# A change to a kernel

A Trainium2 kernel in Tile. Each change is traced through the code before it is run; then its result is given, and at the end why.

## The reference

~~~python
import numpy as np
import jax
import jax.numpy as jnp
def _softmax(x, axis=-1):
    return jax.nn.softmax(x, axis=axis)
def _gelu(x):
    return jax.nn.gelu(x, approximate=True)
def _silu(x):
    return jax.nn.silu(x)
def _sigmoid(x):
    return jax.nn.sigmoid(x)
def _layernorm(x, axis=-1, eps=1e-05):
    m = jnp.mean(x, axis=axis, keepdims=True)
    v = jnp.var(x, axis=axis, keepdims=True)
    return (x - m) / jnp.sqrt(v + eps)
def _scatter_add(tgt, idx, src, axis=0):
    return tgt.at[idx].add(src)
def _segment_sum(src, seg, n):
    return jax.ops.segment_sum(src, seg, n)
kernel_name = 'mk_gnn_resnorm_d1_gnn_r16_4ca5b6'
def setup_inputs(seed: int=0):
    np.random.seed(seed)
    _w = jnp.asarray
    def _rec_inputs():
        import jax
        import jax.numpy as jnp
        _gk = jax.random.key(seed)
        x = -0.0002221 + 1 * jax.random.normal(jax.random.fold_in(_gk, 1), (3125, 768), jnp.float32)
        _s = jax.random.randint(jax.random.fold_in(_gk, 2), (25000,), 0, 3125, jnp.int32)
        _d = jax.random.randint(jax.random.fold_in(_gk, 3), (25000,), 0, 3125, jnp.int32)
        _loop = jnp.arange(3125, dtype=jnp.int32)
        src = jnp.concatenate([_s, _d, _loop])
        dst = jnp.concatenate([_d, _s, _loop])
        _o = jnp.argsort(dst, stable=True)
        src = src[_o]
        dst = dst[_o]
        edge_type_3 = jax.random.randint(jax.random.fold_in(_gk, 12), (53125,), 0, 3, jnp.int32)
        return (x, src, dst, edge_type_3)
    x, src, dst, edge_type_3 = _rec_inputs()
    def _L0_gnn_setup():
        import jax, jax.numpy as jnp
        import numpy as np
        NEG_SLOPE = 0.2
        EPS = 1e-16
        N_NODES = 2048
        N_EDGES = 10000
        DIM = 768
        HEADS1 = 4
        OUT1 = DIM // HEADS1
        HEADS2 = 1
        OUT2 = DIM
        N_REL = 3
        def rgat_conv(x, W, q, k, b, src, dst, etype, heads, out_ch, n_nodes):
            xr = jnp.einsum('nd,rdf->rnf', x, W)
            oi = xr[etype, dst]
            oj = xr[etype, src]
            qi = oi @ q
            kj = oj @ k
            alpha = jax.nn.leaky_relu(qi + kj, NEG_SLOPE)
            m = jax.ops.segment_max(alpha, dst, num_segments=n_nodes)
            e = jnp.exp(alpha - m[dst])
            z = jax.ops.segment_sum(e, dst, num_segments=n_nodes)
            a = e / (z[dst] + EPS)
            msg = (a[:, :, None] * oj.reshape(-1, heads, out_ch)).reshape(-1, heads * out_ch)
            out = jax.ops.segment_sum(msg, dst, num_segments=n_nodes)
            return out + b
        key = jax.random.key(seed)
        ks = jax.random.split(key, 12)
        s = 0.02
        return {'x': jax.random.normal(ks[0], (N_NODES, DIM), dtype=jnp.float32), 'edge_index': jax.random.randint(ks[1], (2, N_EDGES), 0, N_NODES, dtype=jnp.int64), 'edge_type': jax.random.randint(ks[2], (N_EDGES,), 0, N_REL, dtype=jnp.int64), 'W1': jax.random.normal(ks[3], (N_REL, DIM, HEADS1 * OUT1), dtype=jnp.float32) * s, 'q1': jax.random.normal(ks[4], (HEADS1 * OUT1, HEADS1), dtype=jnp.float32) * s, 'k1': jax.random.normal(ks[5], (HEADS1 * OUT1, HEADS1), dtype=jnp.float32) * s, 'b1': jnp.zeros((HEADS1 * OUT1,), dtype=jnp.float32), 'W2': jax.random.normal(ks[6], (N_REL, DIM, HEADS2 * OUT2), dtype=jnp.float32) * s, 'q2': jax.random.normal(ks[7], (HEADS2 * OUT2, HEADS2), dtype=jnp.float32) * s, 'k2': jax.random.normal(ks[8], (HEADS2 * OUT2, HEADS2), dtype=jnp.float32) * s, 'b2': jnp.zeros((HEADS2 * OUT2,), dtype=jnp.float32)}
    _L0_gnn_all = _L0_gnn_setup()
    _L0_gnn_in = {k: v for k, v in _L0_gnn_all.items() if k in ('W1', 'q1', 'k1', 'b1', 'W2', 'q2', 'k2', 'b2')}
    del _L0_gnn_all
    return {'x': x, 'src': src, 'dst': dst, 'edge_type_3': edge_type_3, 'L0_gnn_W1': _L0_gnn_in['W1'], 'L0_gnn_q1': _L0_gnn_in['q1'], 'L0_gnn_k1': _L0_gnn_in['k1'], 'L0_gnn_b1': _L0_gnn_in['b1'], 'L0_gnn_W2': _L0_gnn_in['W2'], 'L0_gnn_q2': _L0_gnn_in['q2'], 'L0_gnn_k2': _L0_gnn_in['k2'], 'L0_gnn_b2': _L0_gnn_in['b2']}
def reference(x, src, dst, edge_type_3, L0_gnn_W1, L0_gnn_q1, L0_gnn_k1, L0_gnn_b1, L0_gnn_W2, L0_gnn_q2, L0_gnn_k2, L0_gnn_b2):
    import jax
    import jax.numpy as jnp
    def _L0_gnn_ref(x, edge_index, edge_type, W1, q1, k1, b1, W2, q2, k2, b2):
        import jax, jax.numpy as jnp
        import numpy as np
        NEG_SLOPE = 0.2
        EPS = 1e-16
        N_NODES = 2048
        N_EDGES = 10000
        DIM = 768
        HEADS1 = 4
        OUT1 = DIM // HEADS1
        HEADS2 = 1
        OUT2 = DIM
        N_REL = 3
        def rgat_conv(x, W, q, k, b, src, dst, etype, heads, out_ch, n_nodes):
            xr = jnp.einsum('nd,rdf->rnf', x, W)
            oi = xr[etype, dst]
            oj = xr[etype, src]
            qi = oi @ q
            kj = oj @ k
            alpha = jax.nn.leaky_relu(qi + kj, NEG_SLOPE)
            m = jax.ops.segment_max(alpha, dst, num_segments=n_nodes)
            e = jnp.exp(alpha - m[dst])
            z = jax.ops.segment_sum(e, dst, num_segments=n_nodes)
            a = e / (z[dst] + EPS)
            msg = (a[:, :, None] * oj.reshape(-1, heads, out_ch)).reshape(-1, heads * out_ch)
            out = jax.ops.segment_sum(msg, dst, num_segments=n_nodes)
            return out + b
        src, dst = (edge_index[0], edge_index[1])
        n = x.shape[0]
        h = rgat_conv(x, W1, q1, k1, b1, src, dst, edge_type, HEADS1, OUT1, n)
        h = jax.nn.elu(h)
        out = rgat_conv(h, W2, q2, k2, b2, src, dst, edge_type, HEADS2, OUT2, n)
        return out
    edge_index = jnp.stack([src, dst])
    x = _layernorm(x + _L0_gnn_ref(x, edge_index, edge_type_3, L0_gnn_W1, L0_gnn_q1, L0_gnn_k1, L0_gnn_b1, L0_gnn_W2, L0_gnn_q2, L0_gnn_k2, L0_gnn_b2), axis=-1)
    return x
_drawn_inputs = setup_inputs
def setup_inputs(seed=0):
    import zlib
    import numpy as np
    out = dict(_drawn_inputs(seed))
    spreads = {'L0_gnn_b1': (0.0, 0.1), 'L0_gnn_b2': (0.0, 0.1)}
    factors = {'L0_gnn_W1': 2.93, 'L0_gnn_q1': 8.0, 'L0_gnn_k1': 8.0, 'L0_gnn_q2': 8.0, 'L0_gnn_k2': 8.0}
    for name, (base, spread) in spreads.items():
        noise = np.random.default_rng([zlib.crc32(name.encode()), seed]).standard_normal(out[name].shape)
        drawn = base * np.exp(spread * noise) if base else spread * noise
        out[name] = jnp.asarray(drawn.astype(out[name].dtype))
    for name, factor in factors.items():
        out[name] = (out[name] * factor).astype(out[name].dtype)
    return out
~~~

## The kernel

This version passes the check below. Parts that the changes do not touch are left out, as marked.

~~~python
from contextlib import ExitStack
import concourse.bass as bass
import concourse.tile as tile
from concourse import mybir
from concourse._compat import with_exitstack
from concourse.masks import make_identity
F32 = mybir.dt.float32
F32R = mybir.dt.float32r
F16 = mybir.dt.float16
BF = mybir.dt.bfloat16
I32 = mybir.dt.int32
AF = mybir.ActivationFunctionType
# ... lines 13 to 17 left out
P = 128
# ... lines 19 to 26 left out
SL = 17
# ... lines 28 to 31 left out
SHIFT = 40
WINDOW = ((0, 3), (0,), (0,), (0,), (0, 1), (0, 1), (1,), (1,), (1, 2), (1, 2), (2,), (2,), (2, 3), (2, 3), (3,), (3,),
          (3,))
ROUNDS = ((0, 8), (4, 12), (2, 6, 10, 15), (5, 13), (1, 9, 14), (3, 7, 11, 16))
# ... lines 36 to 50 left out
):
# ... lines 52 to 55 left out
    NB = (N + P - 1) // P
# ... lines 57 to 62 left out
    EP = 125
# ... lines 64 to 68 left out
    LL = FRONT + E + BACK
    NK = (NB - 1) * SL + SLF
    V, S, G, T = nc.vector, nc.scalar, nc.gpsimd, nc.tensor
    OOB = float(1 << 20)
    dram = ctx.enter_context(tc.tile_pool(name="fdram", bufs=1, space=DRAM))
    keep = ctx.enter_context(tc.tile_pool(name="keep", bufs=1))
    first_rows = {0: 0, 1: 1, 2: 2}
    ed_d = dram.tile([4, LL], F32, name="ed_d")
# ... lines 77 to 86 left out
    G.iota(row, pattern=[[1, P]], base=0, channel_multiplier=0, allow_small_or_imprecise_dtypes=True)
    col = keep.tile([P, 1], F32, name="fcol")
    G.iota(col, pattern=[[0, 1]], base=0, channel_multiplier=1, allow_small_or_imprecise_dtypes=True)
# ... lines 90 to 100 left out
    after = keep.tile([P, 1], F32, name="after")
    V.tensor_single_scalar(after, col, float(SHIFT), op=ALU.is_equal)
# ... lines 103 to 122 left out
    class Buffers:
        def __init__(self):
            w = [("W", i) for i in range(R * DT)]
            self.waiting = w[:10] + [("x", 0)] + w[10:] + [("x", b) for b in range(1, NB)]
            self.spare = list(range(6)) + [7]
            self.at = {}
        def __getitem__(self, key):
            t = share[self.at[key]]
# ... lines 131 to 134 left out
        def free(self, *key):
            self.spare.append(self.at.pop(key))
            self.go()
        def go(self):
            while self.waiting and self.spare:
                key = self.waiting.pop(0)
                self.at[key] = self.spare.pop(0)
# ... lines 142 to 144 left out
                elif kind == "x":
                    n = min(P, N - i * P)
                    nc.sync.dma_start(self[key][:n], x[i * P:i * P + n, :])
    def prepare(work, bank, wide, half):
# ... lines 149 to 168 left out
        store(ed_d[1], dB)
        G.dma_start(ed_d[:, :FRONT], front)
        n = BACK // FRONT
        G.dma_start(ed_d[:, FRONT + E:].rearrange("r (c k) -> r c k", c=n),
# ... lines 173 to 180 left out
        store(ed_d[0], rx)
        yield
        win = wide[:EP, :ET + P]
        c = ed_d[1:2, FRONT:FRONT + 1]
# ... lines 185 to 188 left out
        store(ed_d[2], tf)
# ... lines 190 to 209 left out
        store(ed_d[3], df)
# ... lines 211 to 225 left out
    def split_parts(work, pts, w, name="t"):
        parts = []
        for i, pt in enumerate(pts):
            H, L = (work.tile([P, 2, w if name != "t" else 2 * P], F32R, name=f"{name}{s}{i}",
                              bufs=2 if name == "t" else 1) for s in "HL")
            S.copy(H[:, :, :w], pt[:, :, :w])
# ... lines 232 to 242 left out
    def weights_kq(buf, work, psum, bank, kqr, wk, kqs, wH, wL, nodes, more):
# ... lines 244 to 248 left out
        def turn(m):
            raw = [buf["W", 2 * m + c] for c in range(2)]
            pts = transposes(psum, raw)
            for c in range(2):
# ... lines 253 to 255 left out
                S.copy(hi, raw[c])
# ... lines 257 to 259 left out
        def product(m, parts):
# ... lines 261 to 264 left out
            S.copy(sm[:16], pk[:16, :2 * P])
# ... lines 266 to 292 left out
    def nodes_kq(buf, pre, work, psum, bank, wk, kqs, wH, wL, qq, more, edges_ready):
# ... lines 294 to 304 left out
        def product(m, parts):
# ... lines 306 to 309 left out
            S.copy(sm[:48, :w], pk[:48])
            return sm
        def place(m, sm):
# ... lines 313 to 319 left out
            S.copy(g[:, :nb], pb[:, :48 * nb].rearrange("p (c k) -> p c k", c=nb))
# ... lines 321 to 329 left out
        def first(i):
# ... lines 331 to 346 left out
            S.copy(o.rearrange("p (h f) -> p h f", h=H1)[:, 2 * c:2 * c + 2, :F1],
# ... lines 348 to 365 left out
        for m in range(1, NCH + 2):
            if m >= NCH:
                place(m - 2, prod.pop(m - 2))
            elif m > 1:
# ... lines 370 to 378 left out
    def base(b):
        return SLF + (b - 1) * SL if b else 0
# ... lines 381 to 384 left out
    def rounds(b):
        return [[j for j in r if j < slots(b)] for r in ROUNDS]
    regs = {}
# ... lines 388 to 400 left out
    def start(b, into):
        if b == 0:
            return 0
        if b not in into:
            into[b] = nc.sync.value_load(starts[0:1, 0, b:b + 1], min_val=0, max_val=E)
        return into[b]
# ... lines 407 to 410 left out
    def at(t, rw, off, ap, s):
        c = t[rw:rw + 1, bass.ds(s + (FRONT + off), 1)]
        return bass.AP(tensor=c.tensor, offset=c.offset, ap=ap)
# ... lines 414 to 417 left out
    def c_load(work, b):
        r0 = start(b, regs)
        n = slots(b)
        nx = work.tile([P, 1], F32, name="nx", bufs=1)
        nc.sync.dma_start(nx, at(ed_d, 1, n * P, [[0, P], [1, 1]], r0))
        dw = work.tile([SL, P], F32, name="dw", bufs=1)
        nc.sync.dma_start(dw[:n], at(ed_d, 1, 0, [[P, n], [1, P]], r0))
        c_st[b] = nx, dw
    def a_load(pre, b):
        s = a_st[b] = {}
        r0 = start(b, regs)
        s["T"] = edge_rows[b % 2]
        nc.sync.dma_start(s["T"][:3 * (SL + 1)], at(ed_d, 0, -SHIFT, [[LL, 3], [P, SL + 1], [1, P]], r0))
    def a_load2(work, b):
        s = a_st[b]
        r0 = start(b, regs)
        s["sT"] = work.tile([P, CAP], BF, name="sT", bufs=2)
        nc.sync.dma_start(s["sT"][:, SHIFT:], at(dr_d, 0, 0, [[0, P], [1, CAP - SHIFT]], r0))
        nc.sync.dma_start(s["sT"][:, :SHIFT], at(dr_d, 0, slots(b) * P - SHIFT, [[0, P], [1, SHIFT]], r0))
        s["q"] = work.tile([P, H1 * R * 3], BF, name="q1", bufs=2)
        nc.sync.dma_start(s["q"], nodes(b, q1_d))
# ... lines 439 to 449 left out
    def segments(at, end, every):
        while at < end:
            n = min(end, (at // every + 1) * every) - at
            yield (*divmod(at, every), n)
            at += n
    def phase1(pre, work, psum, wH, wL, qq):
# ... lines 456 to 465 left out
        def a_window(b):
            s = st[b]
            s["f"] = work.tile([H1 * (SL + 1), 3 * P + 1], F32, name="w", bufs=2)
            nc.sync.dma_start(s["f"], at(ed_d, 3, -P - 1 - SHIFT, [[P, SL + 1], [0, H1], [1, 3 * P + 1]],
                                             start(b, regs)))
# ... lines 471 to 477 left out
        def a_index2(b):
            pT = st[b]["pi"]
            c = SL + 1
            p3 = pT[:SHIFT, :3 * c].rearrange("p (r k) -> p r k", r=3)
# ... lines 482 to 552 left out
        def a_alpha(b):
# ... lines 554 to 559 left out
            V.tensor_copy(s["al"][:SHIFT, slots(b) + 1, :], s["al"][:SHIFT, 1, :])
# ... lines 561 to 567 left out
        def a_scan(b):
# ... lines 569 to 576 left out
            S.activation(s["e"], s["e"], AF.Exp)
# ... lines 578 to 580 left out
        def a_put(b):
            p = st.pop(b)["pa"][:, 3 * P:3 * P + HS].rearrange("p (j h) -> p j h", h=H1)
            V.tensor_copy(pall[:, b], p[:, :SL])
            V.tensor_copy(pall[:SHIFT, b, 0, :], p[:SHIFT, slots(b)])
# ... lines 585 to 587 left out
        spare = {NB - 2: dict(name="kq2", bufs=1), NB - 1: dict(name="w2hl", bufs=1)}
        def d_turn(b):
            xr = xs.pop(b)
            xt[b] = work.tile([P, 2, DT, P], F32R, **spare.get(b, dict(name="xT", bufs=2)))
# ... lines 592 to 596 left out
        def d_split(b):
            xr, p3 = st.pop(("x", b))
            xT = xt[b].rearrange("p s (c t) n -> p s c (t n)", c=2)
            S.copy(xT[:, 0], p3)
# ... lines 601 to 629 left out
        def d_row(b, f, n, po):
            got = 0
            for r, at, m in segments(f, f + n, D):
                if at == 0:
# ... lines 634 to 639 left out
                for h, at_, k in segments(at, at + m, F1):
                    if at_ == 0 and k == F1 and h % 2 == 0 and at + m >= (h + 2) * F1:
                        S.copy(o.rearrange("p (h f) -> p h f", h=H1)[:, h:h + 2, :F1],
                               po[:, got:got + 2 * F1].rearrange("p (h f) -> p h f", h=2))
                    elif not (at_ == 0 and k == F1 and h % 2 and at <= (h - 1) * F1):
                        S.copy(o[:, h * CW + at_:h * CW + at_ + k], po[:, got:got + k])
                    got += k
                if b >= GB and r == R - 1 or at + m == D:
                    c = 0
                    if b >= GB and r == R - 1:
                        c = at // F1 * CW + at % F1
                    e = RW if at + m == D else c + m // F1 * CW + m % F1
# ... lines 652 to 664 left out
        def w_split(i):
# ... lines 666 to 668 left out
            S.copy(hl[:, 0, :], w)
# ... lines 670 to 696 left out
        def even_gather(done, m):
            while asked and done * NE >= COLS * STEPS * (base(asked[0][0]) + asked[0][1] + 8 - AHEAD):
# ... lines 699 to 703 left out
        def a_loads(b):
            a_load(pre, b)
        def c_loads(b):
            c_load(work, b)
        def a_loads2(b):
            a_load2(work, b)
# ... lines 710 to 712 left out
        NE = base(NB - LATE)
# ... lines 714 to 720 left out
        turn = [base(b) * STEPS // NE for b in range(NB - LATE)]
# ... lines 722 to 724 left out
        for b in range(1, NB):
            more = {1: 3, 2: 2}.get(b, 0)
            for d, f in chain:
# ... lines 728 to 732 left out
                elif b < NB - LATE:
# ... lines 734 to 743 left out
        for b in reversed(range(NB)):
            for d, f in steps:
# ... lines 746 to 749 left out
                elif d == -9:
# ... lines 751 to 762 left out
        for n in range(max(ev) + 1):
# ... lines 764 to 788 left out
            elif b == 2 + R * DT and i == 0:
# ... lines 790 to 800 left out
    def phase2(work, psum, wH, wL):
# ... lines 802 to 811 left out
        blk = {}
# ... lines 813 to 822 left out
        def l_load(b):
            t = work.tile([P, D], F32, name="y", bufs=1)[:HS]
            late["f"], late["e"] = t[:, :3 * P + 1], t[:, 3 * P + 1:4 * P + 1]
            nc.sync.dma_start(late["f"], at(ed_d, 3, -P - 1 - SHIFT, [[P, SL + 1], [0, H1], [1, 3 * P + 1]],
                                             start(b, regs)))
        def l_alpha(b):
# ... lines 829 to 831 left out
            V.tensor_copy(al[:SHIFT, SL + 1, :], al[:SHIFT, 1, :])
# ... lines 833 to 837 left out
        def l_scan(b):
# ... lines 839 to 845 left out
            S.activation(e, e, AF.Exp)
        def l_back(b):
            T.transpose(late["pa"][:, 3 * P:3 * P + HS], late["e"], ident[:HS, :HS])
        def l_put(b):
            p = late["pa"][:, 3 * P:3 * P + HS].rearrange("p (j h) -> p j h", h=H1)
            V.tensor_copy(pall[:, b], p[:, :SL])
            V.tensor_copy(pall[:SHIFT, b, 0, :], p[:SHIFT, SL])
# ... lines 853 to 868 left out
        def sums(k):
            b, j = in_turn(k)
            n = [i for i, r in enumerate(rounds(b)) if r[-1] == j]
            batch = [x for x in (BATCHES if b else [[m] for m in range(len(ROUNDS))]) if n and n[0] == x[-1]]
# ... lines 873 to 900 left out
        def e_x(b):
            s = blk[b]
            s["ey"] = work.tile([P, D], F32, name="ey", bufs=1)
            S.activation(s["ey"], s["y"], AF.Exp)
# ... lines 905 to 908 left out
        def e_first(b):
# ... lines 910 to 919 left out
            for h in range(H1):
# ... lines 921 to 923 left out
                if h % 2:
                    f = slice(h // 2 * HALF, (h // 2 + 1) * HALF)
                    S.activation(ey[:, f], y[:, f], AF.Exp)
            busy(14)
            for c in range(2):
# ... lines 929 to 933 left out
                S.copy(hT[:, 0, c], pt[:, c, :3 * P])
# ... lines 935 to 947 left out
        def e_s(b):
# ... lines 949 to 951 left out
            S.copy(hT[:, 0], p3)
# ... lines 953 to 975 left out
        def d_row(b, p):
# ... lines 977 to 979 left out
            if p == 0:
                s["rows"] = nodes(b, tab2.rearrange("(n r) f -> n r f", r=R))
                s["q"] = work.tile([P, R], F32, name="q2", bufs=2)
                s["k"] = work.tile([P, R], F32, name="k2", bufs=2)
                V.tensor_copy(s["q"], po[:, :R])
                V.tensor_copy(s["k"], po[:, R:KQ])
            for r, at, m in segments(max(f, KQ) - KQ, f + n - KQ, D):
                o = rows[r]
                if at == 0 and r > 0:
                    V.tensor_copy(o[:, 0:1], s["k"][:, R - 1 - r:R - r])
                a = 1 if at == 0 and r == 0 else 0
                got = KQ + r * D + at - f
                S.copy(o[:, 1 + at - a:1 + at + m], po[:, got - a:got + m])
                last = b == NB - 1 and r == R - 1
                if last or at + m == D:
                    c = 1 + at if last and at else 0
                    e = RW if at + m == D else 1 + at + m
                    nc.sync.dma_start(s["rows"][:, r, c:e], o[:, c:e])
        def d_q(b):
            split3([q2s[:, b, :, i] for i in range(3)], blk[b]["q"], work, [P, R])
        ev = {}
        def when(k, f, *a):
            ev.setdefault(k, []).append((f, a))
        LAG = 5
        first = SLF + LAG - 1
        for i, b in enumerate(order):
            e = SLF + i * SL + LAG
            if i > 0:
                for d, f in ((1, e_y), (2, e_x), (3, e_h), (6, e_t), (8, e_s), (8, e_s2)):
                    when(e + d, f, b)
            e += 12
            for m in range(6 * R):
                k = e + m * SL // (6 * R) if i else first + 5 + m * (SL + 9) // (6 * R)
                when(k, d_part, b, m)
                for p, (f, n) in enumerate(PIECES):
                    if m < (f + n) * 6 * R / WW <= m + 1:
                        when(k + 1, d_row, b, p)
            when(e + 2 + SL, d_q, b)
        at_key = {base(2 + i // KEYS) + KEY_AT[i % KEYS]: [key_] for i, key_ in enumerate(keys)}
        for i in range(LATE):
            e = base(2 + (SL * (i + 1) - 1) // KEYS + 2) + LAG
            for d, f in ((8, l_load), (9, l_alpha), (9, l_max), (12, l_scan), (13, l_back), (16, l_put)):
                when(e + d, f, NB - LATE + i)
        for k in range(max(ev) + 1):
            if k < NK:
                gather(k)
            for i in at_key.get(k, ()):
                key(*i)
            if 0 <= k - LAG < NK:
                sums(k - LAG)
            if k == first:
                e_first(order[0])
            if 0 <= k - LAG + 2 < NK:
                high(k - LAG + 2)
            for f, a in ev.get(k, []):
                f(*a)
            if k == NK + LAG:
                for b in range(len(xbs)):
                    x_load3(b)
    def x_load3(b):
        nc.sync.dma_start(xbs[b % len(xbs)], nodes(b, xb_d))
    def phase3(work, psum):
        xbs.append(work.tile([P, D], F32, name="xb3", bufs=1))
        x_load3(len(xbs) - 1)
        NG = 44
        gs = work.tile([P, NG, RW], F32, name="G", bufs=1)
        als = [work.tile([P, SL + 3], F32, name=f"al2_{i}", bufs=1) for i in range(2)]
        for t in als:
            V.memset(t, 0.0)
        blk = {}
        st = {}
        whole_dep = mybir.DependencyInfo(mybir.DependencyClass.Sync, mybir.DependencyReason.DATA)
        stored = []
        landed = {}
        one = work.tile([1, P], BF, name="one", bufs=1)
        V.memset(one, 1.0)
        PLACES = [(j, w[0]) for j, w in enumerate(WINDOW)] + [(j, w[-1]) for j, w in enumerate(WINDOW) if len(w) > 1]
        assert [j for j, _ in PLACES[SL:]] == [0, 4, 5, 8, 9, 12, 13]
        dl_p = psum.tile([P, 512], F32, name="dl_p", bufs=1)[:, :NB * SL].rearrange("p (b j) -> p b j", j=SL)
        V.tensor_copy(dl_p, dl[:, :, :SL])
# ... lines 1060 to 1070 stand in the diff
        def a_spread(b, i):
            s = blk[b]
            if i == 0:
                s["sT"] = work.tile([P, CAP], BF, name="sT", bufs=1)
            n = min(4, SL - 4 * i) * P
            bc = psum.tile([P, 512], F32, name="bc", bufs=1)
            T.matmul(bc[:, :n], one, s["d"][:, 4 * i * P:4 * i * P + n], start=True, stop=True)
            s["bc", i] = bc, n
        def a_spread2(b, i):
            s = blk[b]
            bc, n = s["bc", i]
            V.tensor_scalar(s["sT"][:, 4 * i * P:4 * i * P + n], bc[:, :n], cols[:, b:b + 1], None, op0=ALU.is_equal)
        def a_q(b):
            s = blk[b]
            s["oh"] = work.tile([P, SL, R * 3], F32, name="oh", bufs=2)
            V.tensor_tensor(s["oh"], rel[:, b, :, None].to_broadcast([P, SL, R * 3]),
                            rel3.rearrange("p r s -> p (r s)")[:, None, :].to_broadcast([P, SL, R * 3]),
                            op=ALU.is_equal)
        def a_q2(b):
            s = blk[b]
            nq = R * 3
            pq = s["pq"] = psum.tile([P, 512], F32, name="pq", bufs=1)
            for j in range(SL):
                T.matmul(pq[:, j * nq:(j + 1) * nq], s["sT"][:, j * P:(j + 1) * P],
                         q2s[:, b].rearrange("p r s -> p (r s)"), start=True, stop=True)
        def a_q3(b):
            s = blk[b]
            oh = s["oh"]
            V.tensor_mul(oh, oh, s["pq"][:, :SL * R * 3].rearrange("p (j k) -> p j k", j=SL))
            s["qe"] = work.tile([P, SL], F32, name="qe", bufs=2)
            V.tensor_reduce(s["qe"], oh, AX.X, ALU.add)
        def a_alpha(b):
            s = blk[b]
            a = work.tile([P, SL], F32, name="a", bufs=2)
            i = 0
            while i < slots(b):
                c = (base(b) + i) % NG
                n = min(slots(b) - i, NG - c)
                V.tensor_add(a[:, i:i + n], s["qe"][:, i:i + n], gs[:, c:c + n, 0])
                i += n
            if i < SL:
                V.tensor_copy(a[:, i:], s["qe"][:, i:])
            al = als[b % 2]
            V.scalar_tensor_tensor(al[:, 1:SL + 1], a, NEG_SLOPE, a, op0=ALU.mult, op1=ALU.max)
            V.tensor_copy(al[:SHIFT, slots(b) + 1:slots(b) + 2], al[:SHIFT, 1:2])
        def a_turn(b):
            pa = blk[b]["pa"] = psum.tile([P, 512], F32, name="pa", bufs=1)
            for c in range(3):
                T.transpose(pa[:SL + 1, c * P:(c + 1) * P], als[b % 2][:, c:c + SL + 1], ident)
        def a_scan(b):
            s = blk[b]
            pa, f = s["pa"], s["f"]
            F = work.tile([SL + 1, 3 * P], F32, name="F", bufs=1)
            V.tensor_tensor_scan(F, f[:, 0:3 * P], pa[:SL + 1, :3 * P], -3e38, op0=ALU.add, op1=ALU.max)
            B = work.tile([SL + 1, 2 * P], F32, name="B", bufs=1)
            V.tensor_tensor_scan(B[:, ::-1], f[:, P + 1:3 * P + 1][:, ::-1], F[:, P:3 * P][:, ::-1], -3e38,
                                 op0=ALU.add, op1=ALU.max)
            s["e"] = work.tile([SL + 1, P], F32, name="e", bufs=2)
            V.tensor_sub(s["e"], pa[:SL + 1, P:2 * P], B[:, :P])
        def a_exp(b):
            e = blk[b]["e"]
            S.activation(e, e, AF.Exp)
        def a_back(b):
            s = blk[b]
            T.transpose(s["pa"][:, 3 * P:3 * P + SL + 1], s["e"], ident[:SL + 1, :SL + 1])
        def a_put(b):
            s = blk[b]
            s["p"] = work.tile([P, SL], F32, name="p2", bufs=3)
            V.tensor_copy(s["p"], s["pa"][:, 3 * P:3 * P + SL])
            k = 3 * P + slots(b)
            V.tensor_copy(s["p"][:SHIFT, 0:1], s["pa"][:SHIFT, k:k + 1])
        def marks(b):
            o = blk[b]["marks"] = work.tile([P, len(PLACES), 32], F32, name="marks", bufs=2)
            a = 0
            while a < len(PLACES):
                e, (j, t) = a, PLACES[a]
                while e < len(PLACES) and PLACES[e] == (j + e - a, t):
                    e += 1
                V.tensor_tensor(o[:, a:e, :], row[:, None, 32 * t:32 * t + 32].to_broadcast([P, e - a, 32]),
                                dl_p[:, b, j:j + e - a, None].to_broadcast([P, e - a, 32]), op=ALU.is_equal)
                a = e
        def weigh(b):
# ... lines 1153 to 1155 left out
            V.tensor_copy(pa[:SHIFT, 3 * P:3 * P + 1], pa[:SHIFT, k:k + 1])
# ... lines 1157 to 1163 left out
        def sums(b, n):
# ... lines 1165 to 1168 left out
            for c in range(2):
                for j, t in o:
# ... lines 1171 to 1173 left out
                    m = T.matmul(acc[32 * t:32 * t + 32, c, :HALF + c], blk[b]["marks"][:, PLACES.index((j, t)), :],
                             gs[:, (base(b) + j) % NG, 1 + c * HALF:][:, :HALF + c], start=(j == u[0]), stop=(j == u[-1]))
# ... lines 1176 to 1190 left out
            assert twos == [0, 4, 5, 8, 9, 12, 13]
            for o, q in ((one1, p[:, :, None].to_broadcast([P, SL, 32])),
                         (one2[:, 1:].rearrange("p (a c) f -> p a c f", c=2),
                          p[:, 4:16].rearrange("p (a c) -> p a c", c=4)[:, :, :2, None].to_broadcast([P, 3, 2, 32])),
                         (one2[:, 0], p[:, 0:1].to_broadcast([P, 32]))):
                V.tensor_tensor(o, o, q, op=ALU.mult)
        def busy(n):
            bc = psum.tile([P, 512], F32, name="bc", bufs=1)
            for _ in range(n):
                T.matmul(bc[:, :P], ident, ident, start=True, stop=True)
        def sums_last(c):
            b = NB - 1
            acc = psum.tile([P, 2, 512], F32, name="acc", bufs=2)
            blk[b]["acc", c] = acc
            f, n = ((0, FIRST), (FIRST, 512))[c]
            o = [(j, t) for r in rounds(b) for j in r for t in WINDOW[j]]
            for j, t in o:
                u = [x for x, y in o if y == t]
                T.matmul(acc[32 * t:32 * t + 32, 0, :n], place(j, t), gs[:, (base(b) + j) % NG, 1 + f:1 + f + n],
                         start=(j == u[0]), stop=(j == u[-1]))
        def e_last(c):
            s = blk[NB - 1]
            acc = s["acc", c][:, 0]
            f, n = ((0, FIRST), (FIRST, D - FIRST))[c]
            if c == 1:
                s["rz"] = work.tile([P, 1], F32, name="rz", bufs=2)
                V.tensor_scalar(s["rz"], acc[:, n:n + 1], EPS, None, op0=ALU.add)
                V.reciprocal(s["rz"], s["rz"])
                s["y"] = xbs[(NB - 1) % len(xbs)]
                s["stats"] = work.tile([P, 2, V.BN_STATS_DIM], F32, name="stats", bufs=2)
            y = s["y"][:, f:f + n]
            V.scalar_tensor_tensor(y, acc[:, :n], s["rz"], y, op0=ALU.mult, op1=ALU.add)
            V.bn_stats(s["stats"][:, c, :], y)
        def windows():
            lim = work.tile([P, 2, SL], F32, name="lim", bufs=1)
            for j in range(SL):
                V.memset(lim[:, 0, j:j + 1], 32.0 * WINDOW[j][0])
                V.memset(lim[:, 1, j:j + 1], 32.0 * WINDOW[j][-1] + 32.0)
            V.memset(lim[:, 1, 0:1], 32.0 * WINDOW[0][0] + 32.0)
            V.memset(lim[:SHIFT, 0, 0:1], 32.0 * WINDOW[0][-1])
            V.memset(lim[:SHIFT, 1, 0:1], 32.0 * WINDOW[0][-1] + 32.0)
            own = work.tile([P, NB], F32, name="own3", bufs=1)
            V.tensor_sub(own, n_all[:, 1:NB + 1], n_all[:, :NB])
            v = [work.tile([P, NB, SL], BF, name=f"v{i}", bufs=1) for i in range(2)]
            d = dl[:, :, :SL]
            V.tensor_tensor(v[0], d, lim[:, 0, None, :].to_broadcast([P, NB, SL]), op=ALU.is_ge)
            V.tensor_tensor(v[1], d, lim[:, 1, None, :].to_broadcast([P, NB, SL]), op=ALU.is_lt)
            V.tensor_mul(v[0], v[0], v[1])
            V.tensor_tensor(v[1], d, own[:, :, None].to_broadcast([P, NB, SL]), op=ALU.is_lt)
            V.tensor_tensor(v[1], v[1], v[0], op=ALU.is_gt)
            out_ = work.tile([P, 1], F32, name="outside", bufs=1)
            V.tensor_reduce(out_, v[1].rearrange("p b j -> p (b j)"), AX.X, ALU.add)
            return out_
        def windows2(out_):
            po = psum.tile([P, 512], F32, name="bc", bufs=1)
            T.matmul(po[:1, :1], out_, rel3[:, 1, 0:1], start=True, stop=True)
            V.tensor_add(bad[:, 0:1], bad[:, 0:1], po[:1, :1])
            V.tensor_add(flag, bad[:, 0:1], bad[:, 1:2])
        def e_y(b):
            s = blk[b]
            acc = s["acc"]
            rz = work.tile([P, 1], F32, name="rz", bufs=2)
            V.tensor_scalar(rz, acc[:, 1, HALF:HALF + 1], EPS, None, op0=ALU.add)
            V.reciprocal(rz, rz)
            y = s["y"] = xbs[b % len(xbs)]
            yc = y.rearrange("p (c f) -> p c f", c=2)
            V.scalar_tensor_tensor(yc, acc[:, :, :HALF], rz, yc, op0=ALU.mult, op1=ALU.add)
        def e_n(b):
            s = blk[b]
            y = s["y"]
            if b < NB - 1:
                stats = work.tile([P, 2, V.BN_STATS_DIM], F32, name="stats", bufs=2)
                for c in range(2):
                    V.bn_stats(stats[:, c, :], y[:, c * HALF:(c + 1) * HALF])
            else:
                stats = s["stats"]
            s["mv"] = work.tile([P, V.BN_AGGR_DIM], F32, name="mv", bufs=2)
            V.bn_aggr(s["mv"], stats)
            s["sd"] = work.tile([P, 1], F32, name="sd", bufs=2)
            V.tensor_scalar(s["sd"], s["mv"][:, 1:2], LN_EPS, None, op0=ALU.add)
# ... lines 1271 to 1280 stand in the diff
            V.reciprocal(sd, sd)
            s["low"] = work.tile([P, 1], F32, name="low", bufs=2)
            V.scalar_tensor_tensor(s["low"], s["mv"][:, 0:1], -1.0, sd, op0=ALU.mult, op1=ALU.mult)
        def e_out(b):
            s = blk[b]
            y = s["y"]
            if b < NB - 1:
                S.activation(y, y, AF.Identity, bias=s["low"], scale=s["sd"])
            else:
                S.activation(y[:, :HALF], y[:, :HALF], AF.Identity, bias=s["low"], scale=s["sd"])
                V.tensor_scalar(y[:, HALF:], y[:, HALF:], s["sd"], s["low"], op0=ALU.mult, op1=ALU.add)
            if b == NB - 1:
                i = G.indirect_dma_start(out=out, out_offset=_index(oidx), in_=y, in_offset=None, bounds_check=N - 1,
                                         oob_is_err=False)
            elif b == 0:
                i = nc.sync.dma_start(out[0:P, :], y)
            else:
                n = nc.sync.value_load(starts[0:1, 2, b:b + 1], min_val=0, max_val=N - P)
                i = nc.sync.dma_start(out[bass.ds(n, P), :], y)
            if b > 0:
                tc.add_manual_dep(i.ins, stored[-1].name, whole_dep, reason="the next group's rows go over this one's")
            stored.append(i.ins)
        ev = {}
        def when(k, f, *a):
# ... lines 1305 to 1312 stand in the diff
            for d, f in ((10, a_q), (11, a_q2), (12, a_q3)):
                when(q + d, f, b)
            e = base(b) + slots(b)
            for d, f in ((2, a_alpha), (3, a_turn), (4, a_scan), (5, a_exp), (6, a_back), (7, a_put)):
                if f is not a_put or b == NB - 1:
                    when(e + d, f, b)
            s = base(b) + LAG + max(slots(b) - SL, -1)
            if b < NB - 1:
# ... lines 1321 to 1331 stand in the diff
                s = NK + 8
                when(s, weigh_last)
                for f in (sums_last, e_last):
                    for c in (1, 0):
                        when(s + 1, f, c)
                s += 4
            for d, f in ((0, e_y), (1, e_n), (4, e_sd), (5, e_low), (7, e_out)):
                if f is e_y and b == NB - 1:
# ... lines 1340 to 1345 stand in the diff
        when(NK + 6, e_ready, AF.Sqrt)
        for k in range(max(ev) + 1):
            if k < NK:
                gather(k)
            for f, a in ev.get(k, []):
                f(*a)
            if k == 0:
                outside = windows()
            if k == 1:
                windows2(outside)
    with tc.manual_schedule():
        with tc.tile_pool(name="share", bufs=1) as pool:
            share = [pool.tile([P, RW], F32, name=f"share{i}") for i in range(9)]
            two = pall.rearrange("p b j h -> p (b j h)")
            xbs = [t[:, :D] for t in share] + [two[:, i * D:(i + 1) * D] for i in range(2)]
            with tc.tile_pool(name="wbuf", bufs=1) as wbuf:
                wH = wbuf.tile([P, DT, WW], F32R, name="wH")
                wL = wbuf.tile([P, DT, WW], F32R, name="wL")
                with tc.tile_pool(name="pre", bufs=1) as pre:
                    qq = pre.tile([P, NB, H1, R], F32, name="qq")
                    with tc.tile_pool(name="work0", bufs=1) as work, tc.tile_pool(
                        name="psum0", bufs=1, space=PSUM
                    ) as psum:
                        bank = psum.tile([P, 512], F32, name="bank")
                        bits = prepare(work, bank, share[8], share[6].bitcast(BF))
                        def more(n):
                            for _ in range(n):
                                next(bits, None)
                        buf = Buffers()
                        buf.go()
                        kqr = work.tile([P, DT, 2, H1], F32, name="kqr", bufs=1)
                        for s, name in ((0, "k"), (1, "q")):
                            nc.scalar.dma_start(kqr[:, :, s, :], l1[name].rearrange("(t p) h -> p t h", p=P))
                        wk, kqs = (work.tile([P, DT, P], F32R, name=n) for n in ("wk", "kqs"))
                        for _ in range(2):
                            edge_rows.append(pre.tile([64, P], F32, name=f"T{len(edge_rows)}"))
                            V.memset(edge_rows[-1], 0.0)
                        def edges_ready():
                            more(100)
                            a_load(pre, 0)
                        turns = nodes_kq(buf, pre, work, psum, bank, wk, kqs, wH, wL, qq, more, edges_ready)
                        weights_kq(buf, work, psum, bank, kqr, wk, kqs, wH, wL, next(turns), more)
                        next(turns)
                    with tc.tile_pool(name="work1", bufs=1) as work, tc.tile_pool(
                        name="psum1", bufs=1, space=PSUM
                    ) as psum:
                        phase1(pre, work, psum, wH, wL, qq)
                with tc.tile_pool(name="work2", bufs=1) as work, tc.tile_pool(name="psum2", bufs=1, space=PSUM) as psum:
                    phase2(work, psum, wH, wL)
            with tc.tile_pool(name="work3", bufs=1) as work, tc.tile_pool(name="psum3", bufs=1, space=PSUM) as psum:
                phase3(work, psum)
    return nc.values_load(flag, min_val=0, max_val=1 << 24)
@with_exitstack
def kernel_body(
    ctx: ExitStack,
    tc: tile.TileContext,
    x: bass.AP,
    src: bass.AP,
    dst: bass.AP,
    etype: bass.AP,
    layers,
    out: bass.AP,
):
    nc = tc.nc
    N, D = x.shape
    R = layers[0]["W"].shape[0]
    E = src.shape[0]
    NB = (N + P - 1) // P
    NP = NB * P
    DT = D // P
    HALF = D // 2
    EP = 125
    ET = E // EP
    assert EP * ET == E and D % P == 0
    NS = (E + NB * P) // P + 1
    NSP = (NS + GRP - 1) // GRP * GRP
    GG, GJ = 17, 25
    assert GG * GJ == ET
    dram = ctx.enter_context(tc.tile_pool(name="dram", bufs=1, space=DRAM))
    const = ctx.enter_context(tc.tile_pool(name="const", bufs=1))
# ... lines 1426 to 1431 left out
    nc.gpsimd.iota(row, pattern=[[1, P]], base=0, channel_multiplier=0,
                   allow_small_or_imprecise_dtypes=True)
    col = const.tile([P, 1], F32, name="col")
    nc.gpsimd.iota(col, pattern=[[0, 1]], base=0, channel_multiplier=1,
# ... lines 1436 to 1477 left out
    def dense(ly, block, w, rows, tab, qtab, work, psum, before=None):
# ... lines 1479 to 1530 left out
        blk = prep.tile([EP, ET], I32, name="blk")
        nc.vector.tensor_single_scalar(blk, dsti, 7, op=ALU.logical_shift_right)
# ... lines 1533 to 1555 left out
    def place_edges(prep, psum, erec, oh, s, cnt, below, ones):
# ... lines 1557 to 1568 left out
        base = prep.tile([EP, NB], F32, name="base")
        nc.vector.tensor_scalar(base, start[:EP, :NB], float(P), -1.0, op0=ALU.mult, op1=ALU.add)
        nc.vector.tensor_add(base, base, pc[:EP, 1, :NB])
        nc.vector.tensor_add(s, s, base[:, :, None].to_broadcast([EP, NB, ET]))
# ... lines 1573 to 1591 left out
        nc.gpsimd.iota(ks, pattern=[[1, NS]], base=0, channel_multiplier=0,
# ... lines 1593 to 1600 left out
        for b in range(NB):
            at, end = start[:, b:b + 1], start[:, b + 1:b + 2]
            nc.vector.scalar_tensor_tensor(sb, ks, at, sb, op0=ALU.is_ge, op1=ALU.add)
            nc.vector.scalar_tensor_tensor(first, ks, at, first, op0=ALU.is_equal, op1=ALU.add)
# ... lines 1605 to 1607 left out
        nc.vector.scalar_tensor_tensor(last, sb, float(P), last, op0=ALU.mult, op1=ALU.add)
# ... lines 1609 to 1626 left out
    def edges(ly, tab, qtab, agg, work, psum):
# ... lines 1628 to 1667 left out
        def maxima(k):
# ... lines 1669 to 1677 left out
            nc.scalar.activation(sc, fall, AF.Exp)
# ... lines 1679 to 1685 left out
        def weights(k):
# ... lines 1687 to 1690 left out
            nc.scalar.activation(p, ex, AF.Exp)
# ... lines 1692 to 1695 left out
        def sums(k):
# ... lines 1697 to 1733 left out
        stages = [(load, 0), (scores, 3), (by_node, 4), (maxima, 5), (by_edge, 6), (weights, 7), (sums, 8),
# ... lines 1735 to 1766 left out
    with tc.tile_pool(name="prep", bufs=1) as prep, tc.tile_pool(name="dwork", bufs=2) as work, tc.tile_pool(
# ... lines 1768 to 1787 left out
    with tc.tile_pool(name="dwork2", bufs=2) as work, tc.tile_pool(name="dpsum2", bufs=2, space=PSUM) as psum:
        bias1 = spread_bias(l1, work)
        def h_block(b):
# ... lines 1791 to 1796 left out
            nc.scalar.activation(low[:n], low[:n], AF.Exp)
# ... lines 1798 to 1832 left out
def kernel(**inputs):
# ... lines 1834 to 1845 left out
    layers = [
        {**{n: args[f"L0_gnn_{n}{i}"] for n in ("W", "q", "k", "b")}, "H": int(inputs[f"L0_gnn_q{i}"].shape[1]),
         "name": f"sums{i}"}
# ... lines 1849 to 1860 left out
~~~

## The check

Each version is built for the chip and then run in the instruction-level simulator with its race detector on. The run must end, and the outputs must be finite and agree with the reference within bounds. A version can fail by a data race, a semaphore race, a deadlock, NaN or inf, wrong values, a read of memory that it has not written, or a refusal by the build. The simulator fills memory that was never written with NaN and refuses most reads of bytes that still belong to an earlier tile. Tile gives a tile its slot at its first write; tiles of one tag take their slots in the order in which the code first writes them, while other ready work may be reordered; a deadlock over slots is found when the kernel is built.

## Change 1, to the kernel above

~~~diff
--- before.py
+++ after.py
@@ -1060,11 +1060,14 @@
         def gather(k):
             b, j = slot(k)
             landed[b, j] = gather_rows(gs[:, k % NG, :], tab2, b, j).ins.name
+        def a_load2(b):
+            s = blk[b]
+            r0 = start(b, regs)
+            s["f"] = work.tile([SL + 1, 3 * P + 1], F32, name="f", bufs=2)
+            nc.sync.dma_start(s["f"], at(ed_d, 3, -P - 1 - SHIFT, [[P, SL + 1], [1, 3 * P + 1]], r0))
         def a_load(b):
             s = blk[b] = {}
             r0 = start(b, regs)
-            s["f"] = work.tile([SL + 1, 3 * P + 1], F32, name="f", bufs=2)
-            nc.sync.dma_start(s["f"], at(ed_d, 3, -P - 1 - SHIFT, [[P, SL + 1], [1, 3 * P + 1]], r0))
             s["d"] = work.tile([1, CAP], BF, name="d", bufs=2)
             nc.sync.dma_start(s["d"][:, SHIFT:], at(dr_d, 0, 0, [[CAP, 1], [1, CAP - SHIFT]], r0))
             nc.sync.dma_start(s["d"][:, :SHIFT], at(dr_d, 0, slots(b) * P - SHIFT, [[CAP, 1], [1, SHIFT]], r0))
@@ -1271,10 +1274,10 @@
         def e_sd(b):
             sd = blk[b]["sd"]
             S.activation(sd, sd, AF.Sqrt)
-        spare = work.tile([1, 1], F32, name="spare", bufs=1)
+        spare = work.tile([1, 2], F32, name="spare", bufs=1)
         V.memset(spare, 1.0)
         def e_ready(f):
-            S.activation(spare, spare, f)
+            S.activation(spare[:, 1:2], spare[:, 0:1], f)
         def e_low(b):
             s = blk[b]
             sd = s["sd"]
@@ -1305,8 +1308,9 @@
             ev.setdefault(k, []).append((f, a))
         LAG = SL + 10
         for b in range(NB):
-            when(max(base(b) - 12, 0), a_load, b)
-            q = base(b) - 4 if b > 1 else 2 + 12 * b
+            when(max(base(b) - 17, 0), a_load, b)
+            when(max(base(b) - 12, 0), a_load2, b)
+            q = max(base(b) - 10, 27) if b > 1 else 2 + 12 * b
             for i in range(5):
                 when(q + 2 * i, a_spread, b, i)
                 when(q + 1 + 2 * i, a_spread2, b, i)
@@ -1321,11 +1325,13 @@
                 when(base(b) + (9 if b else 2), marks, b)
                 when(e + 7, weigh, b)
             for n in range(len(ROUNDS)):
-                if b < NB - 1:
+                if b < NB - 2:
+                    when(e + (9 + 2 * n if n < 4 else 17 + n), sums, b, n)
+                elif b < NB - 1:
                     when(e + 9 + n // 2, sums, b, n)
                 else:
                     when(base(b) + 2 * n, high_last, n)
-            s += len(ROUNDS)
+            s += len(ROUNDS) + (7 if b < NB - 2 else 0)
             if b + len(xbs) < NB:
                 when(s + 30, x_load3, b + len(xbs))
             if b == NB - 1:
@@ -1340,6 +1346,8 @@
                     continue
                 late = {e_n: NK + 1, e_sd: NK + 1, e_low: NK + 9, e_out: NK + 9}
                 when(late[f] if b == NB - 2 and f in late else s + d, f, b)
+            if b < NB - 2:
+                when(s + 7, e_ready, AF.Exp)
         for k, n in ((NK + 1, 8), (NK + 3, 8), (NK + 6, 4)):
             when(k, busy, n)
         when(NK + 1, e_ready, AF.Exp)
~~~

### Trace

1. The diff, in order.
   - `a_load` loses the `f` load. `a_load2(b)` now allocates tag `f` (bufs=2) and loads it on the sync queue from `ed_d`.
   - `spare` grows from [1,1] to [1,2]. `e_ready` reads column 0 and writes column 1 on ScalarE.
   - `a_load` moves to `max(base(b) - 17, 0)`, and `a_load2` takes the old step, `max(base(b) - 12, 0)`. `q` becomes `max(base(b) - 10, 27)` for b > 1, which moves the users of `d`, `sT`, `bc`, `oh`, `pq` and `qe`.
   - For b < NB-2, `sums` spreads to e+9, 11, 13, 15, 21, 22. This touches `marks`, `gs` and `acc`.
   - For those b, `s` grows by 7, which moves `e_y` through `e_out` and `x_load3`.
   - A new `e_ready(AF.Exp)` runs at s+7.

2. Numbers. N=3125 gives NB=25. SL=17, NG=44 and LAG=27. `base(b)` is SLF+17(b-1). The value of SLF is left out; `if i < SL` in `a_alpha` points to slots(0) at or just below 17. SLF=16 is used as a sample, and limits are noted. In each step k, `gather(k)` comes first, then the events in order of b and of insertion.

3. Does `blk[b]` exist when `a_load2` runs? For b=0 both are at step 0, and `a_load` is inserted first. For b=1, `a_load` is at 0 and `a_load2` at 4. For b=2 they are at 16 and 21, and for b=24 at base-17 and base-12. The dict is always made first, and the first reader of `d`, `a_spread`, comes at 2, 14, 27 and base-10, after its load.

4. `f`, bufs=2. Its only reader is `a_scan` at e+4, which is base+21 for a 17-slot block. f(b+2) is first written at base(b+2)-12 = base(b)+22. For b=0 the scan is at SLF+4 and f(2) at SLF+5. The old reader always comes before the new writer. The shape [18,385] and the address pattern are unchanged.

5. `d`, bufs=2, loaded earlier. Would d(2) go over d(0) while it is still needed? d(0) is read by `a_spread(0, i)` at 2, 4, ..., 10, and d(2) is issued at step SLF=16. d(3) is issued at 33, and d(1) is read last at 22. In the middle, d(b+2) comes at base(b)+17 and the last read of d(b) at base(b)-2. The slot is released by instructions earlier in the code, so the sync queue has no backward wait.

6. `sT`, bufs=1, is the tight one. b=0: `a_q2` reads at 13, and sT(1) is first written by `a_spread2` at 15. b=1: `a_q2` at 25; b=2 starts at q=max(23,27)=27 and writes at 28. b=2: `a_q2` at 38, and b=3 has q=40 and writes at 41. Middle: `a_q2(b)` at base+1, and the next write at base+8. Even SLF=13 would put both in step 38, with block 2's read inserted first. Closed by the 27 in the `max`.

7. `bc` (one PSUM bank) alternates matmul at q+2i and VectorE read at q+2i+1. Blocks occupy 2–11, 14–23, 27–36, 40–49. `windows2` is in step 1 and `busy` begins at NK+1, so no live tile is cut. `pq` is written at q+11 and read at q+12, once per block. PSUM remains dl_p 1, bc 1, pq 1, pa 1, acc 2x2 = 8 banks.

8. `qe` and `oh`, bufs=2. `qe(b)` is now written at base+2 and read in `a_alpha` at base+19. qe(b+1) comes at base+19 in the other slot, and qe(b+2) at base+36. At the start: writes 14, 26, 39, 52; reads 18, 35, 52, 69. qe(2) at 39 follows the read of qe(0) at 18, and qe(3) at 52 follows 35. `oh` is allocated at q+10 and dies at q+12.

9. Does a late `sums` still find its rows in `gs`? The last one is at e+22 = base+39. Slot base+0 is rewritten by `gather(base+44)`. For b=0 the last sums is at SLF+22=38, before step 44. Last trips: b=22 ends at base(22)+39, gathers stop at NK-1=base(22)+50, and row base(22)+0 is reused at base(22)+44. Each gather waits only on work earlier in the code.

10. `marks`, bufs=2. marks(b) is written at base+9, weighed at e+7=base+24, and read last at base+39. marks(b+2) is written at base+43. For b=0 the last read is SLF+22 and marks(2) is at SLF+26. Four steps remain, so neither wrong marks nor a slot cycle results. `weigh` still precedes sums 0 (e+7 against e+9), and pa(b+1) is first written at e+20.

11. `acc`, bufs=2, and its reader. Would `e_y` read before the last round? s = base+27+0+6+7 = base+40, and the last sums is at base+39. For b=0 with SLF=16, s=39 against 38; with 17 or 18, s again lies one past. b=23 keeps sums to base+28 and e_y at base+33. acc(b+1) opens at base+43, after e_y(b). `sums_last` opens two tiles at NK+9, with e_y(23) at NK-1. The lines choosing `u` inside `sums` are left out; round order is unchanged, and no other block's sums fall between rounds of one block. Because only matmuls into different banks come between, accumulation bits stay: the Trainium skill's PSUM page limits a first matmul's clear to its own bank and the quadrants it writes.

12. The tail. e_n(22) is at base(22)+41, e_out(22) at base(22)+47 = NK-4, e_n(23) at NK+1 and e_out(23) at NK+9. Hence `stats`, `mv`, `sd`, `low` and `rz` with two slots are never three live. `stored` still grows in order of b, so the overlapping output rows keep their chain through `stored[-1]`.

13. `x_load3`: with 12 buffers (9+2+1), block b's reload is at s+30 = base+70, after e_out at base+47 and long before e_y(b+12) at base+244. The reload follows the store in code, and Tile orders the overlap.

14. `e_ready`. `V.memset(spare, 1.0)` writes both columns before the loop. Column 0 is never rewritten, so each result is exp(1) or sqrt(1): no growth to inf over 23 calls. Operands are single SBUF floats on ScalarE, which is legal. Repeated writes of column 1 are tracked, and the engine queue is FIFO per the Trainium skill. The table change to Exp comes after `e_out(b)` in the same step, and table loads are placed per activation, so values are unaffected. The tile grows by 4 bytes within its padding.

15. Weighing. No fault was met. The riskiest new access is the last `sums` round at base+39, reading `marks` and `gs`; `marks(b+2)` at base+43, `gather` at base+44 and `e_y` at base+40 close it. What remains uncertain is the left-out body of `sums`. The forecast is that the version passes.

Verdict before the run: it passes the check (chance of passing: 90 in 100).

### Result

The version passed the check. It also gave the right result on a Trainium2 chip.

## Why change 1 passed

A near version produced NaN or inf:

~~~text
NonfiniteError: dt.float32@spare_17991_set:[[1, 1], [1, 1]]_acted has 1 nonfinite elements, 100%
~~~

From that version to this one:

~~~diff
--- before.py
+++ after.py
@@ -1275,8 +1275,8 @@
             sd = blk[b]["sd"]
             S.activation(sd, sd, AF.Sqrt)
-        spare = work.tile([1, 1], F32, name="spare", bufs=1)
+        spare = work.tile([1, 2], F32, name="spare", bufs=1)
         V.memset(spare, 1.0)
         def e_ready(f):
-            S.activation(spare, spare, f)
+            S.activation(spare[:, 1:2], spare[:, 0:1], f)
         def e_low(b):
             s = blk[b]
~~~

The change adds `when(s + 7, e_ready, AF.Exp)` for every b < NB-2: 23 new Exp calls on one tile. That is where it could most easily have broken, and it is where the near version did. There `S.activation(spare, spare, f)` worked in place on a [1, 1] tile set to 1.0 once. Each call fed the next: 1, 2.718, about 15.15, about 3.8e6, and the fourth Exp exceeds fp32. The message names exactly this write: `spare_17991`, pattern `[[1, 1], [1, 1]]`, 1 nonfinite element, 100%. It does not say which call; the fourth is arithmetic from the code.

In this version `S.activation(spare[:, 1:2], spare[:, 0:1], f)` reads column 0 and writes column 1. `V.memset(spare, 1.0)` fills both and no printed line writes column 0 again, so each result is exp(1) or sqrt(1). The passing kernel before the change had the in-place form too, but its printed calls are one Exp at NK + 1 and one Sqrt at NK + 6, which stay finite.

The deciding rule comes from the check and the message: no inf may turn up in an activation's result, even in a value that no output uses. The moved loads and sums keep their margins, such as `max(base(b) - 10, 27)`, and the run passed.

The trace in hindsight. The forecast was right. Step 14 decided it: "Column 0 is never rewritten, so each result is exp(1) or sqrt(1)". It asked about growth to inf, which is the near version's failure, though step 15 ranked the last `sums` round as the riskier place. Recounted: 23 added Exp calls (b = 0 to 22), `sums` ending at base+39 against `e_y` at base+40, `marks(b+2)` at base+43, `gather` at base+44, NK = base(22)+51. 

Step 2 took SLF=16 as a sample, since its definition is left out. Steps 9 and 11 rested on the left-out bodies of `gather_rows` and `sums`. The pass shows that neither made this version fail the check; the chip result was right as well.

To carry over. When a change repeats a dummy activation that only preloads a table, check whether it reads its own output, and iterate the function over all the calls: in-place Exp from 1.0 overflows fp32 at the fourth.
